# A change to a kernel

A Trainium2 kernel in raw Bass. Each change is traced through the code before it is run; then its result is given, and at the end why.

## The inputs

From the reference program:

~~~python
kernel_name = 'mk_prb_d2_jaxref_r8_b1c2cc'
~~~

The reference program's inputs, by name, type and shape:

~~~text
L0_attn_x: float32 [8, 256, 256]
L0_attn_W: float32 [256, 256]
L0_attn_lam_logit: float32 [4]
L0_attn_eta: float32 [4]
L0_attn_gamma: float32 [256]
L0_attn_beta: float32 [256]
L0_ffn_Wg: float32 [8, 256, 256]
L0_ffn_Wu: float32 [8, 256, 256]
L0_ffn_Wd: float32 [8, 256, 256]
L0_ffn_Ga: float32 [2, 256, 64]
L0_ffn_Gb: float32 [2, 64, 256]
L0_ffn_Ua: float32 [2, 256, 64]
L0_ffn_Ub: float32 [2, 64, 256]
L0_ffn_Da: float32 [2, 256, 64]
L0_ffn_Db: float32 [2, 64, 256]
L0_ffn_Wr: float32 [256, 8]
L0_ffn_temperature: float32 [1]
L1_attn_Wr: float32 [256, 256]
L1_attn_Wk: float32 [256, 256]
L1_attn_Wv: float32 [256, 256]
L1_attn_Wo: float32 [256, 256]
L1_attn_decay: float32 [256]
L1_attn_gn_weight: float32 [256]
L1_attn_gn_bias: float32 [256]
L1_ffn_gate_w: float32 [8, 256]
L1_ffn_expert_w: float32 [8, 256, 256]
L1_ffn_expert_b: float32 [8, 256]
~~~

## The kernel

This version passes the check below. Parts that the changes do not touch are left out, as marked.

~~~python
import math
from contextlib import ExitStack
import numpy as np
import concourse.bass as bass
from concourse import mybir
from concourse.alu_op_type import AluOpType as ALU
F32 = mybir.dt.float32
F32R = mybir.dt.float32r
I32 = mybir.dt.int32
U32 = mybir.dt.uint32
ACT = mybir.ActivationFunctionType
AX = mybir.AxisListType
P = 128
BATCH, TIME, D = 8, 256, 256
E = 8
RANK = 64
LORA = 6
KC = D // P
GB = 2
GT = GB * TIME
TILES = GT // P
GROUPS = BATCH // GB
LAST = GROUPS - 1
SCAN_AT = (5, 5, 5, 5)
NORM_AT = (4, 5, 5, 5)
REGION = LAST * GT
PIECES = 2 * LAST * GT // P + E - 1
SPARE = PIECES * P
UNITS = (PIECES + 1) // 2
UNIT_TILES = [range(2 * u, min(2 * u + 2, PIECES)) for u in range(UNITS)]
STAGES = 8
RINGS = 8
WIDE_UNITS = range(4, 9)
SCANS = 4
PAIRS = E // 2
JOBS = PAIRS * TILES
# ... lines 37 to 50 left out
WHERE = {name: n for n, name in enumerate(NAMES)}
MATS = len(NAMES)
WHOLE = slice(0, TILES)
LORA_NAMES = ("gate0", "up0", "gate1", "up1", "down0", "down1")
CHUNKS = ((0, 1), (1, 2), (2, 4), (4, 5), (5, 8), (8, 10), (10, 13), (13, 17), (17, 21), (21, 25), (25, 28),
          (28, 32), (32, 36), (36, 37))
CHUNK_OF = {n: c for c, (first, end) in enumerate(CHUNKS) for n in range(first, end)}
# ... lines 58 to 67 left out
        self.eng, self.sem, self.count = eng, sem, 0
# ... lines 69 to 72 left out
def build(nc, x, weights, lora_gu, lora_down, small, bias, gamma_row, beta_row, sorted_rows, returned, part, out):
    ctx = ExitStack()
    with ctx:
        def sb(name, shape, dt=F32):
            return ctx.enter_context(nc.sbuf_tensor(name, shape, dt))
        def sem(name):
            return ctx.enter_context(nc.semaphore(name))
# ... lines 80 to 103 left out
        rows = [sb(f"rows{n}", [P, TILES, D]) for n in range(2)]
        ln = sb("ln", [P, TILES, D])
        xT_hi = sb("xT_hi", [P, KC, GT], F32R)
        xT_lo = sb("xT_lo", [P, KC, GT], F32R)
        y_at = nc.sbuf_base
        sb("y_area", [P, 2, KC, GT])
        yT_hi = nc.alloc_sbuf_tensor_at("yT_hi", [P, KC, GT], F32R, offset=y_at)
        yT_lo = nc.alloc_sbuf_tensor_at("yT_lo", [P, KC, GT], F32R, offset=y_at + KC * GT * 4)
# ... lines 112 to 116 left out
        mid = sb("mid", [P, KC, GT])
        mid_hi = sb("mid_hi", [P, 2, KC, GT], F32R)
        mid_lo = sb("mid_lo", [P, 2, KC, GT], F32R)
        r_at = nc.sbuf_base
        r_half = sb("r_half", [P, GT])
        gatesT = nc.alloc_sbuf_tensor_at("gatesT", [BIAS_K, GT], F32R, offset=r_at)
# ... lines 123 to 131 left out
        base = sb("base", [P, E])
        row_gain = sb("row_gain", [P, TILES, 2])
        row_shift = sb("row_shift", [P, TILES, 2])
        def spent(name, cols):
            return w_raw[0:1, WHERE[name], cols]
        tile_id = spent("down2", slice(0, 32))
        passed = spent("down2", slice(32, 256)).rearrange("p (i e) -> p i e", e=E - 1)
        passed_tiles = spent("down2", slice(256, 480)).rearrange("p (i e) -> p i e", e=E - 1)
        filled = spent("down3", slice(0, E))
        ends = spent("down3", slice(E, 2 * E))
        ones = spent("down3", slice(2 * E, 3 * E))
        owner = spent("down3", slice(32, 64))
        start = spent("down3", slice(64, 96))
        owner_at = spent("down3", slice(128, 160)).bitcast(I32)
        rows_at = spent("down3", slice(160, 192)).bitcast(I32)
        to_row = w_raw[:, WHERE["down3"], 256:288].bitcast(U32)
        spare_row = w_raw[:, WHERE["down3"], 288:320]
        def over(label, tile_at, name, width, count=1):
            return nc.alloc_sbuf_tensor_at(label, [P, count * width], F32, offset=tile_at + WHERE[name] * KC * D * 4)
        PAIRS_AT = [(tile_at, first) for first in (2, 4) for tile_at in (w_hi_at, w_lo_at)]
        PAIRS_AT = [(tile_at, f"gate{first + n}") for tile_at, first in PAIRS_AT for n in range(2)]
        stage = [over(f"stage{n}", *PAIRS_AT[n], D + 1, 2)[:, :].rearrange("p (i d) -> p i d", i=2)
                 for n in range(STAGES)]
        pieceT_hi = [w_hi[:, WHERE[n], :, :].rearrange("p k (i s) -> p k i s", i=2) for n in ("down2", "down3")]
        pieceT_lo = [w_lo[:, WHERE[n], :, :].rearrange("p k (i s) -> p k i s", i=2) for n in ("down4", "down5")]
# ... lines 157 to 166 stand in the diff
        mv0 = sb("mv0", [P, TILES, 2])
        rstd0 = sb("rstd0", [P, TILES])
        shift0 = sb("shift0", [P, TILES])
        stats_h = sb("stats_h", [P, TILES, 6])
        mv_h = sb("mv_h", [P, TILES, 2])
        rstd_h = sb("rstd_h", [P, TILES])
        shift_h = sb("shift_h", [P, TILES])
        stats1 = sb("stats1", [P, TILES, 6])
        mv1 = sb("mv1", [P, TILES, 2])
        rstd1 = sb("rstd1", [P, TILES])
        stats_g = sb("stats_g", [P, GB, KC * 6])
        mv_g = sb("mv_g", [P, GB, 2])
        mean_g = sb("mean_g", [P, GB])
        spread_g = sb("spread_g", [P, GB])
        rstd_g = sb("rstd_g", [P, GB])
        gain_g = sb("gain_g", [P, KC, GB])
        shift_g = sb("shift_g", [P, KC, GB])
        newton = sb("newton", [P, 3, TILES])
        logit0 = sb("logit0", [P, TILES, E])
        th0 = sb("th0", [P, TILES, E])
        dist = sb("dist", [P, TILES, E])
        zone = sb("zone", [P, TILES, E])
        th_e = sb("th_e", [P, 2, TILES, E])
        den_e = sb("den_e", [P, 2, TILES, E])
        halves = den_e[:, :, :, :].rearrange("p a (u v) e -> p (a u) v e", v=2)
# ... lines 192 to 205 left out
        G0, U0, G1, U1, D0, D1, M0, M1 = [
            ctx.enter_context(nc.psum_tensor(n, [P, 512], F32))
            for n in ("G0", "U0", "G1", "U1", "D0", "D1", "M0", "M1")]
        GU = [G0, U0, G1, U1]
        DN = [D0, D1]
        MT = [M0, M1]
# ... lines 212 to 229 left out
        stored = sem("stored")
# ... lines 231 to 247 left out
        chain_back = sem("chain_back")
# ... lines 249 to 263 left out
        gu_ps = sem("gu_ps")
# ... lines 265 to 278 left out
        gates_ready = sem("gates_ready")
        gatesT_ps = sem("gatesT_ps")
        gatesT_ready = sem("gatesT_ready")
        rkv_ps = sem("rkv_ps")
        r_ready = sem("r_ready")
        att_out = sem("att_out")
        moments_ready = sem("moments_ready")
        moments_ps = sem("moments_ps")
        gain_ready = sem("gain_ready")
        normed = sem("normed")
        att_hi_ready = sem("att_hi_ready")
        att_lo_ready = sem("att_lo_ready")
        y_ps = sem("y_ps")
        y_added = sem("y_added")
        proj_ps = sem("proj_ps")
        result_ready = sem("result_ready")
        k_used = sem("k_used")
        v_used = sem("v_used")
        chosen_step = sem("chosen_step")
        rank_ps = sem("rank_ps")
        place_ready = sem("place_ready")
        slots_ready = sem("slots_ready")
        row_gain_ready = sem("row_gain_ready")
        weighted_ready = sem("weighted_ready")
        zero_made = sem("zero_made")
# ... lines 304 to 310 stand in the diff
        unit_T_ps = sem("unit_T_ps")
        unit_hi_ready = sem("unit_hi_ready")
        unit_lo_ready = sem("unit_lo_ready")
# ... lines 314 to 325 stand in the diff
            return tile[:, WHERE[name], k, cols]
        def load_x(eng, g, half):
            source = x[bass.ds(g * GT + half * 2 * P, 2 * P), :]
            eng.dma_start(rows[g % 2][:, 2 * half:2 * half + 2, :], source.rearrange("(t p) d -> p t d", p=P))\
                .then_inc(x_loaded[half], 16)
        def norm_source(g):
            return rows[g % 2] if g < 2 else ln
        def half_cols(h):
            return slice(h * TIME, (h + 1) * TIME)
        def per_batch(a):
            return a.rearrange("p (b t) -> p b t", b=GB)
        def att_of(g):
            return att if g < LAST else att_late
        def att_hi_of(g):
            return yT_hi if g < LAST else mid_hi[:, 1, :, :]
        def att_lo_of(g):
# ... lines 342 to 347 stand in the diff
            return (GU[2 + u % 2] if u in WIDE_UNITS else MT[u % 2]), DN[(u + 1) % 2]
        def logitT(layer):
            return weighted[1][0:2 * E, 2 * layer:2 * layer + 2, 0:D]
        def logit0_bank(g):
            return D0 if g else M0
        def logit1_bank(g):
            return D1 if g < LAST else U0
        def unit_loads(u):
            return 16 * sum(len(UNIT_TILES[n]) for n in range(u % STAGES, u + 1, STAGES))
        def stored_by(end, ring):
            return 16 * sum(len(UNIT_TILES[u]) for u in range(ring, end, RINGS))
        def halves_of(bank):
            return bank[:, :].rearrange("p (n d) -> p n d", n=2)
        block = ctx.enter_context(nc.Block())
        @block.sync
        def _(sp):
            def load_chunk(c):
                first, end = CHUNKS[c]
                sp.dma_start(w_raw[:, first:end, :], weights[:, first:end, :]).then_inc(chunk_loaded[c], 16)
            def load_gu(e):
                rows = slice(e * RANK, (e + 1) * RANK)
                sp.dma_start(gu_factors[rows, :, :], lora_gu[rows, :, :]).then_inc(lora_gu_loaded[e], 16)
            load_x(sp, 0, 0)
            for c in range(6):
                load_chunk(c)
            sp.dma_start(beta[:, :], beta_row[:, :].partition_broadcast(P)).then_inc(beta_loaded, 16)
            load_gu(0)
            load_chunk(6)
            load_gu(1)
            sp.dma_start(down_factors[:, :, :], lora_down[:, :, :]).then_inc(lora_down_loaded, 16)
            sp.wait_ge(bias_made, 1)
            for row in BIAS_ROWS:
                sp.dma_start(bias_raw[row:row + E, :], bias[:, :]).then_inc(bias_loaded, 16)
            for c in range(7, len(CHUNKS)):
                load_chunk(c)
            sp.wait_ge(xn_ready, 2)
            for half in range(2):
                load_x(sp, 1, half)
            sp.wait_ge(toep_made, 1)
            sp.dma_start(gamma[:, :], gamma_row[:, :].partition_broadcast(P)).then_inc(gamma_loaded, 16)
            sp.wait_ge(zero_made, 1)
# ... lines 389 to 405 stand in the diff
            _, at_row = nc.values_load_multi_w_load_instructions(
                rows_at[:, 0:PIECES], engines=[nc.sync.engine], min_val=0, max_val=E * REGION,
                skip_runtime_bounds_check_because="the table holds an expert's region and a block inside it")
            sp.wait_ge(scattered, at(LAST, 16 * 2 * TILES, 0))
            def load_unit(u):
                for i, n in enumerate(UNIT_TILES[u]):
                    sp.dma_start(stage[u % STAGES][:, i, :], sorted_rows[bass.ds(at_row[n], P), :])\
                        .then_inc(unit_loaded[u % STAGES], 16)
# ... lines 414 to 438 stand in the diff
            nc.gpsimd.iota(expert_id[:, :], pattern=[[1, E]], base=0, channel_multiplier=0,
                           allow_small_or_imprecise_dtypes=True).then_inc(const_made, 1)
            nc.gpsimd.memset(carry_gain[:, 0, :], 0.0).then_inc(const_made, 1)
            nc.gpsimd.memset(bias_raw[:, :], 0.0).then_inc(bias_made, 1)
            pool.wait_ge(const_made, 3)
            nc.gpsimd.affine_select(out=ident[:, :], in_=ident[:, :], compare_op=ALU.not_equal, fill=1.0,
                                    base=0, pattern=[[-1, P]], channel_multiplier=1).then_inc(const_made, 1)
            nc.gpsimd.affine_select(out=carry_gain[:, 0, :], in_=carry_gain[:, 0, :],
                                    compare_op=ALU.not_equal, fill=1.0, base=0, pattern=[[-1, TIME]],
                                    channel_multiplier=1).then_inc(const_made, 1)
            def add_beta(g):
                pool.wait_ge(xn_ready, at(g, 2, 2))
                pool.wait_ge(xn_act_ready, at(g, 2, 2))
                for half in range(2):
                    pool.wait_ge(x_loaded[half], at(g, 16, 16))
                for t in range(TILES):
                    last = nc.gpsimd.tensor_tensor(rows[g % 2][:, t, :], rows[g % 2][:, t, :], beta[:, :], ALU.add)
                last.then_inc(beta_added, 1)
            def split_low(first, end):
                for n in range(first, end):
                    pool.wait_ge(high_ready, n + 1)
                    flat = w_lo[:, n, :, :].rearrange("p k d -> p (k d)")
                    nc.gpsimd.tensor_tensor(flat, w_raw[:, n, :],
                                            w_hi[:, n, :, :].rearrange("p k d -> p (k d)").bitcast(F32),
                                            ALU.subtract).then_inc(pool_low_ready, 1)
# ... lines 464 to 473 left out
            for t in range(TILES):
                ins = nc.gpsimd.tensor_tensor(rows[0][:, t, :], rows[0][:, t, :], beta[:, :], ALU.add)
# ... lines 476 to 490 left out
            def scan_add(g):
# ... lines 492 to 496 left out
                for t in range(TILES):
# ... lines 498 to 500 left out
                    nc.gpsimd.tensor_tensor(rows[g % 2][:, t, :], rows[g % 2][:, t, :], scan_part[:, t, :], ALU.add)\
                        .then_inc(scan_added, 1)
            def att_low(g):
                for c in range(KC):
                    pool.wait_ge(att_hi_ready, at(g, KC, c + 1))
                    nc.gpsimd.tensor_tensor(per_batch(att_lo_of(g)[:, c, :]), att_of(g)[:, c, :, :],
                                            per_batch(att_hi_of(g)[:, c, :]).bitcast(F32), ALU.subtract)\
                        .then_inc(att_lo_ready, 1)
# ... lines 509 to 514 left out
                steps(nc.gpsimd.tensor_copy(chosen_ahead[:, 1, :], chosen[:, 0, :]))
                for t in range(1, TILES):
                    steps(nc.gpsimd.tensor_tensor(chosen_ahead[:, t + 1, :], chosen_ahead[:, t, :], chosen[:, t, :],
                                                  ALU.add))
            def number_tokens(g):
                pool.wait_ge(cleared, 16 * (E + 1))
                pool.wait_ge(scattered, at(g, 16 * 2 * TILES, 0))
                for j in range(2):
                    nc.gpsimd.iota(weighted[j][:, :, D], pattern=[[P, TILES]], base=SPARE + j * REGION + g * GT,
                                   channel_multiplier=1, allow_small_or_imprecise_dtypes=True)\
                        .then_inc(tokens_made, 1)
            def scatter(g):
                pool.wait_ge(slots_ready, g + 1)
                pool.wait_ge(tokens_made, 2 * (g + 1))
                for t in range(TILES):
                    for j in range(2):
                        pool.wait_ge(weighted_ready, at(g, 2 * TILES, 2 * t + j + 1))
                        q = g * TILES + t
                        nc.gpsimd.indirect_dma_start(sorted_rows[:, :],
                                                     bass.IndirectOffsetOnAxis(slots[:, q, j:j + 1], 0),
                                                     weighted[j][:, t, :], None).then_inc(scattered, 16)
            def return_rows(u):
                tiles = UNIT_TILES[u]
                pool.wait_ge(to_row_made, u + 1)
                pool.wait_ge(unit_evicted, u + 1)
# ... lines 540 to 559 stand in the diff
                    nc.gpsimd.iota(spare_row, pattern=[[P, 32]], base=0, channel_multiplier=1,
                                   allow_small_or_imprecise_dtypes=True).then_inc(ids_made, 1)
                scan_add(g)
                if 0 < g < LAST:
                    add_beta(g + 1)
                if g == 0:
                    add_beta(1)
                if g < LAST:
                    count_chosen(g)
                    number_tokens(g)
                    if g == LAST - 1:
                        pool.wait_ge(down_ps, at(LAST, 2 * E, 2))
                        nc.gpsimd.iota(tile_id, pattern=[[1, 32]], base=0, channel_multiplier=0,
                                       allow_small_or_imprecise_dtypes=True).then_inc(ids_made, 1)
                    scatter(g)
                    if g == 0:
                        split_low(WHERE["o"], FIRST_MATS)
                    att_low(g)
                    if g == 1:
# ... lines 579 to 591 stand in the diff
                n = WHERE[name]
                if n in VECTOR_LOW:
                    pe.wait_ge(vector_low_ready, VECTOR_LOW.index(n) + 1)
                else:
                    pe.wait_ge(pool_low_ready, POOL_LOW.index(n) + 1)
            def passes(out_ap, pairs, first=True, last=True):
                n = 0
                for a_hi, a_lo, b_hi, b_lo in pairs:
                    for a, b in ((a_hi, b_hi), (a_hi, b_lo), (a_lo, b_hi)):
                        ins = nc.tensor.matmul(out_ap, a, b, start=(first and n == 0),
                                               stop=(last and n == 3 * len(pairs) - 1))
                        n += 1
                return ins
            def lora(i):
                src, row = LORA_FACTORS[i]
                a, b = src[row:row + RANK, 2 * (i % 2), :], src[row:row + RANK, 2 * (i % 2) + 1, :]
                for k in range(KC):
                    ins = nc.tensor.matmul(LORA_PS[i][:, k * D:(k + 1) * D], a[:, k * P:(k + 1) * P], b,
                                           start=True, stop=True)
                ins.then_inc(lora_ps, 1)
            def transpose_x(g):
                for k in range(KC):
                    for t in range(TILES):
                        if k == 0:
                            if t < 2:
# ... lines 617 to 619 left out
                        ins = nc.tensor.transpose(MT[k][:, t * P:(t + 1) * P], ln[:, t, k * P:(k + 1) * P],
                                                  ident[:, :])
                    ins.then_inc(xT_ps, 1)
            def router_start(bank, layer, hi, lo, done):
                for n, (part, k) in enumerate([(part, k) for part in (hi, lo) for k in range(KC)]):
                    if layer and part is lo and k == 0:
                        pe.wait_ge(yT_lo_ready, done[1] * KC)
                    ins = nc.tensor.matmul(bank[0:2 * E, :], routers[:, layer, k, :, :].rearrange("p a e -> p (a e)"),
                                           part[:, k, :], start=n == 0, stop=n == 2 * KC - 1)
# ... lines 629 to 636 left out
            def scan_input(g):
                need("mix")
                for b in range(GB):
                    for half in range(2):
                        cols = slice((2 * b + half) * P, (2 * b + half + 1) * P)
                        ins = passes(MT[b][:, half * D:(half + 1) * D],
# ... lines 643 to 652 left out
            def first_gate_up():
                for up in range(2):
                    n = WHERE[NAMES[up]]
                    cols = slice(0, P)
# ... lines 657 to 667 left out
                    ins.then_inc(gu_ps, 1)
            def gate_up(g, e, chunks=range(KC), between=None):
                for q in [2 * c + up for c in chunks for up in range(2)]:
# ... lines 671 to 680 left out
                    passes(GU[q][:, :], [(w_at(w_hi, name, k, slice(c * P, (c + 1) * P)),
                                          w_at(w_lo, name, k, slice(c * P, (c + 1) * P)),
                                          xT_hi[:, k, :], xT_lo[:, k, :]) for k in range(KC)])\
                        .then_inc(gu_ps, 1)
            def down(g, e):
                need(f"down{ORDER[e]}")
                pe.wait_ge(mid_lo_ready, at(g, 2 * E, 2 * e + 2))
                for t in range(TILES):
# ... lines 689 to 692 left out
                    cols = slice(t * P, (t + 1) * P)
                    ins = passes(DN[t // 2][:, (t % 2) * D:(t % 2 + 1) * D],
# ... lines 695 to 698 left out
            def project_rkv_half(g, h):
                cols = half_cols(h)
                for name, bank in (("r", GU[2 * h]), ("k", GU[2 * h + 1]), ("v", DN[h])):
                    if name == "v":
                        pe.wait_ge(unit_evicted, WIDE_UNITS.stop - 1 + h)
                    for c in range(KC):
                        ins = passes(bank[:, half_cols(c)], [(w_at(w_hi, name, k, slice(c * P, (c + 1) * P)),
                                                              w_at(w_lo, name, k, slice(c * P, (c + 1) * P)),
# ... lines 707 to 709 left out
            def transpose_y(g):
                for t in range(TILES):
                    pe.wait_ge(yn_ready, at(g, TILES, t + 1))
                    for k in range(KC):
                        ins = nc.tensor.transpose(MT[k][:, t * P:(t + 1) * P], ln[:, t, k * P:(k + 1) * P],
# ... lines 715 to 752 left out
            def project_rkv(g, c, tiles=WHOLE):
                cols = slice(tiles.start * P, tiles.stop * P)
                for name, bank in (("r", GU[2 * c]), ("k", GU[2 * c + 1]), ("v", DN[c])):
# ... lines 756 to 761 left out
                    passes(bank[:, cols], [(w_at(w_hi, name, k, slice(c * P, (c + 1) * P)),
                                            w_at(w_lo, name, k, slice(c * P, (c + 1) * P)),
                                            yT_hi[:, k, cols], yT_lo[:, k, cols]) for k in range(KC)])\
                        .then_inc(rkv_ps, 1)
            def expert_pair(g, job):
                pair, t = job // TILES, job % TILES
                c = (job % 4) // 2
                if t == 0:
                    need(f"expert{2 * pair + 1}")
                bank = (GU + MT)[job % 6]
# ... lines 772 to 775 left out
                elif job > 5:
                    pe.wait_ge(y_added, job - 5)
                cols = slice(t * P, (t + 1) * P)
                first = WHERE[f"expert{2 * pair}"]
                passes(bank[:, :].rearrange("p (e d) -> p e d", e=2),
                       [(yT_hi[:, k, cols], yT_lo[:, k, cols],
                         w_hi[:, first:first + 2, k, :], w_lo[:, first:first + 2, k, :]) for k in range(KC)])\
                    .then_inc(y_ps, 1)
            def moments(g, step):
                pe.wait_ge(moments_ready, at(g, 2, step + 1))
                bank = late_banks(g)[1]
                src = mv_g[:, :, 0] if step == 0 else spread_g[:, :]
                nc.tensor.matmul(bank[:, 4 * step:4 * step + GB], mean_w, src, start=True, stop=True)\
                    .then_inc(moments_ps, 1)
            def transpose_gates(g):
                pe.wait_ge(gates_ready, at(g, 1, 1))
                if g < LAST:
                    pe.wait_ge(place_ready, g + 1)
                for t in range(TILES):
                    ins = nc.tensor.transpose(late_banks(g)[0][0:BIAS_K, t * P:(t + 1) * P], gates_wide[:, t, :],
                                              ident[:, :])
                ins.then_inc(gatesT_ps, 1)
            def project_o(g):
                need("o")
                pe.wait_ge(gain_ready, at(g, 1, 1))
                pe.wait_ge(gatesT_ready, at(g, 1, 1))
# ... lines 802 to 813 stand in the diff
            pe.wait_ge(const_made, 5)
            transpose_x(0)
            first_gate_up()
            gate_up(0, 0, [1])
            pe.wait_ge(routers_ready, 1)
            router_start(M0, 0, xT_hi, xT_lo, (logitT_ps[0], 1))
            def unit(u, owners):
                unit_transpose(u)
                if u:
                    unit_product(u - 1, owners)
            def load_owners(first, end):
                pe.wait_ge(table_ready, 1)
                _, some = nc.values_load_multi_w_load_instructions(
                    owner_at[:, first:end], engines=[nc.tensor.engine], min_val=WHERE["expert0"],
                    max_val=WHERE["expert0"] + E - 1,
                    skip_runtime_bounds_check_because="the table holds the number of one of the experts")
                return list(some)
            def group(g, nxt):
                owners = []
                for e in range(1, E):
                    gate_up(g, e, [0])
                    if g == 0 and e == 1:
                        router_end(M0, 0, 0)
                    if g == LAST and e == E - 1:
                        need(f"expert{E - 1}")
# ... lines 839 to 875 left out
                    if e == SCAN_AT[g]:
                        pe.wait_ge(lora_added, LORA)
                        if g:
                            pe.wait_ge(result_ready, at(g - 1, TILES, TILES))
# ... lines 880 to 903 left out
                else:
# ... lines 905 to 928 left out
                    for u in range(12, UNITS):
                        unit(u, owners)
                    unit_product(UNITS - 1, owners)
                    for job in range(JOBS):
                        expert_pair(g, job)
                        if job == 2:
                            pe.wait_ge(unit_evicted, UNITS)
# ... lines 936 to 941 left out
            for g in range(GROUPS):
                group(g, g + 1 if g < LAST else None)
        @block.scalar
        def _(act):
# ... lines 946 to 955 left out
            def x_high(g):
                for k in range(KC):
                    act.wait_ge(xT_ps, at(g, KC, k + 1))
                    copy(xT_hi[:, k, :], MT[k][:, :]).then_inc(xT_hi_ready, 1)
            def z_high(g):
                for b in range(GB):
                    act.wait_ge(z_ps, at(g, GB, b + 1))
                    copy(z_hi[:, :, b, :], halves_of(MT[b])).then_inc(z_hi_ready, 1)
            def silu(g, e, c, mid_used=True):
                act.wait_ge(gu_ps, at(g, 4 * E, 4 * e + 2 * c + 1))
# ... lines 966 to 985 left out
            def scan_norm(g):
                act.wait_ge(scan_stats_ready, at(g, 1, 1))
                for t in range(TILES):
                    nc.scalar.activation(scan_part[:, t, :], MT[t % 2][:, (t // 2) * D:(t // 2 + 1) * D],
# ... lines 990 to 1029 left out
            def weigh(g, tiles):
# ... lines 1031 to 1033 left out
                for t in tiles:
                    for j in range(2):
                        nc.scalar.activation(weighted[j][:, t, 0:D], rows[g % 2][:, t, :], ACT.Identity,
                                             scale=row_gain[:, t, j:j + 1], bias=row_shift[:, t, j:j + 1])\
                            .then_inc(weighted_ready, 1)
            def gates_out(g):
                act.wait_ge(gatesT_ps, at(g, 1, 1))
                copy(gatesT[:, :], late_banks(g)[0][0:BIAS_K, :]).then_inc(gatesT_ready, 1)
# ... lines 1042 to 1058 left out
            def unit_out(u):
                act.wait_ge(unit_ps, u + 1)
                if u >= RINGS:
                    act.wait_ge(made_stored[u % RINGS], stored_by(u, u % RINGS))
                n = len(UNIT_TILES[u])
                copy(made[u % RINGS][:, 0:n, :], unit_banks(u)[1][:, 0:n * D].rearrange("p (i d) -> p i d", i=n))\
# ... lines 1065 to 1069 left out
            def group(g, nxt):
# ... lines 1071 to 1106 left out
                def y_high():
                    for k in range(KC):
                        act.wait_ge(yT_ps, at(g, KC, k + 1))
                        copy(yT_hi[:, k, :], MT[k][:, :]).then_inc(yT_hi_ready, 1)
# ... lines 1111 to 1124 left out
                else:
# ... lines 1126 to 1138 left out
                    for u in range(12, UNITS):
                        unit(u)
                    unit_out(UNITS - 1)
# ... lines 1142 to 1146 left out
                    for t in range(TILES):
                        act.wait_ge(result_ready, at(g, TILES, t + 1))
                        act.dma_start(out[g * GT + t * P:g * GT + (t + 1) * P, :], rows[g % 2][:, t, :])\
                            .then_inc(stored, 16)
            for g in range(GROUPS):
                group(g, g + 1 if g < LAST else None)
        @block.vector
        def _(dve):
# ... lines 1155 to 1203 left out
            def x_low(g):
                for k in range(KC):
                    dve.wait_ge(xT_hi_ready, at(g, KC, k + 1))
                    low(xT_lo[:, k, :], MT[k][:, :], xT_hi[:, k, :]).then_inc(xT_lo_ready, 1)
            def z_low(g):
                for b in range(GB):
                    dve.wait_ge(z_hi_ready, at(g, GB, b + 1))
                    low(z_lo[:, :, b, :], halves_of(MT[b]), z_hi[:, :, b, :]).then_inc(z_lo_ready, 1)
            def scan_stats(g):
                dve.wait_ge(h_ps, at(g, 2, 2))
                norm_stats(scan, [MT[t % 2][:, (t // 2) * D:(t // 2 + 1) * D] for t in range(TILES)],
# ... lines 1215 to 1280 left out
            def mid_mul(g, e, chunks=range(KC)):
                for c in chunks:
                    dve.wait_ge(silu_ready, at(g, 2 * E, 2 * e + c + 1))
                    dve.wait_ge(gu_ps, at(g, 4 * E, 4 * e + 2 * c + 2))
# ... lines 1285 to 1290 left out
            def down_add(g, e, halves=range(2)):
                if e == (0 if g else FIRST_BETA):
                    dve.wait_ge(beta_added, at(g, 1, 1))
                for t in [2 * h + i for h in halves for i in range(2)]:
                    if t % 2 == 0:
                        dve.wait_ge(down_ps, at(g, 2 * E, 2 * e + t // 2 + 1))
                    ins = v.scalar_tensor_tensor(rows[g % 2][:, t, :], DN[t // 2][:, (t % 2) * D:(t % 2 + 1) * D],
                                                 weight0[:, t, ORDER[e]:ORDER[e] + 1], rows[g % 2][:, t, :],
# ... lines 1299 to 1301 left out
            def attention_half_start(g, h):
# ... lines 1303 to 1307 left out
                v.tensor_tensor(att_late[:, :, h, :], att_late[:, :, h, :],
                                DN[h][:, :].rearrange("p (c t) -> p c t", c=KC), ALU.mult).then_inc(v_used, 1)
# ... lines 1310 to 1323 left out
            def y_add(g, h):
# ... lines 1325 to 1327 left out
                for t in (2 * h, 2 * h + 1):
                    ins = v.bn_stats(stats1[:, t, :], rows[g % 2][:, t, :])
# ... lines 1330 to 1333 left out
            def y_out(g):
                for t in range(TILES):
                    v.tensor_scalar(ln[:, t, :], rows[g % 2][:, t, :], mv1[:, t, 0:1], rstd1[:, t:t + 1],
                                    ALU.subtract, ALU.mult).then_inc(yn_ready, 1)
            def y_low(g):
                for k in range(KC):
                    dve.wait_ge(yT_hi_ready, at(g, KC, k + 1))
                    low(yT_lo[:, k, :], MT[k][:, :], yT_hi[:, k, :]).then_inc(yT_lo_ready, 1)
# ... lines 1342 to 1373 left out
            def make_table():
# ... lines 1375 to 1378 left out
                setup(v.scalar_tensor_tensor(filled, only, -float(REGION), base[0:1, :], ALU.mult, ALU.add))
# ... lines 1380 to 1391 left out
                setup(v.scalar_tensor_tensor(start, owner, float(REGION), start, ALU.mult, ALU.add))
                setup(v.tensor_scalar(rows_at, start, float(E * REGION), None, ALU.min))
# ... lines 1394 to 1417 left out
            def attention_start(g, c):
# ... lines 1419 to 1424 left out
                v.tensor_tensor(att[:, c, :, :], att[:, c, :, :],
                                DN[c][:, :].rearrange("p (b t) -> p b t", b=GB), ALU.mult).then_inc(v_used, 1)
# ... lines 1427 to 1445 left out
            def moments_middle(g):
                dve.wait_ge(moments_ps, at(g, 2, 1))
                back(v.tensor_copy(mean_g[:, :], late_banks(g)[1][:, 0:GB]))
                back(v.tensor_tensor(spread_g[:, :], mv_g[:, :, 0], mean_g[:, :], ALU.subtract))
                back(v.tensor_tensor(spread_g[:, :], spread_g[:, :], spread_g[:, :], ALU.mult))
                v.tensor_tensor(spread_g[:, :], spread_g[:, :], mv_g[:, :, 1], ALU.add)\
                    .then_inc(moments_ready, 1)
            def moments_end(g):
                dve.wait_ge(moments_ps, at(g, 2, 2))
                rsqrt(back, rstd_g[:, :], late_banks(g)[1][:, 4:4 + GB], 4 * GN_EPS, GB)
                back(v.tensor_tensor(gain_g[:, :, :], norm_w.unsqueeze(2).broadcast_to([P, KC, GB]),
                                     rstd_g[:, :].unsqueeze(1).broadcast_to([P, KC, GB]), ALU.mult))
                back(v.tensor_tensor(shift_g[:, :, :], gain_g[:, :, :],
                                     mean_g[:, :].unsqueeze(1).broadcast_to([P, KC, GB]), ALU.mult))
                v.tensor_tensor(shift_g[:, :, :], norm_b.unsqueeze(2).broadcast_to([P, KC, GB]),
                                shift_g[:, :, :], ALU.subtract).then_inc(gain_ready, 1)
            def pair_add(g, job):
                pair, t = job // TILES, job % TILES
                dve.wait_ge(y_ps, job + 1)
                for i in range(2):
                    if i:
                        back(ins)
                    ins = v.scalar_tensor_tensor(rows[g % 2][:, t, :], (GU + MT)[job % 6][:, i * D:(i + 1) * D],
                                                 gates[:, t, 2 * pair + i:2 * pair + i + 1], rows[g % 2][:, t, :],
                                                 ALU.mult, ALU.add)
                ins.then_inc(y_added, 1)
            def result(g):
                if g < LAST:
                    dve.wait_ge(weighted_ready, at(g, 2 * TILES, 2 * TILES))
# ... lines 1475 to 1484 stand in the diff
                    dve.wait_ge(lam_tanh, 1)
                    dve.wait_ge(const_made, 5)
                    setup(v.tensor_scalar(lam[:, 0, :], lam[:, 0, :], 0.5, 0.5, ALU.mult, ALU.add))
                unit, run = carry_gain[:, 0, :], carry_gain[:, 1, :]
                for k in scans:
                    setup(v.tensor_tensor_scan(run, lam[:, 0, k:k + 1].broadcast_to([P, TIME]), unit, 0.0,
                                               ALU.mult, ALU.add))
                    setup(v.scalar_tensor_tensor(gamma[:, :], run, lam[:, 1, k:k + 1],
                                                 gamma[:, :] if k else unit, ALU.mult, ALU.add))
                if SCANS - 1 not in scans:
                    v.memset(carrier[:, :], 0.0).then_inc(powers_made, 1)
                else:
                    setup(v.tensor_copy(toep_hi[:, :], gamma[:, :]))
                    low(toep_lo[:, :], gamma[:, :], toep_hi[:, :]).then_inc(toep_made, 1)
            def make_carry_gain(c):
                if c == 0:
                    dve.wait_ge(toep_made, 1)
                    dve.wait_ge(decay_tanh, 1)
                    setup(v.tensor_scalar(decay, decay, 0.5, 0.5, ALU.mult, ALU.add))
                    setup(v.tensor_scalar(decay, decay, 1e-7, None, ALU.max))
                p = carry_gain[:, c, :]
                d = decay[:, c:c + 1].broadcast_to([P, TIME - 1])
                setup(v.memset(p[:, 0:1], 1.0))
                setup(v.tensor_tensor_scan(p[:, 1:TIME], d, d, 1.0, ALU.mult, ALU.min))
                setup(v.tensor_scalar(p, p, 1e10, 1.0, ALU.mult, ALU.min))
            def split_routers():
                dve.wait_ge(small_loaded, 16)
                setup(v.reciprocal(inv_temp[:, :], temp))
                hi, lo = [routers[:, :, :, part, :].rearrange("p n k e -> p (n k) e") for part in range(2)]
# ... lines 1514 to 1527 left out
            setup(v.tensor_scalar(base[:, :], expert_id[:, :], float(REGION), None, ALU.mult))
# ... lines 1529 to 1542 left out
            def group(g, nxt, first=False):
                for e in range(1, E):
                    late = g == LAST and e == E - 1
                    if not (first and e == 1):
# ... lines 1547 to 1549 left out
                        if first and e in (3, 4, 5):
                            add_lora(2 * e - 6)
                            add_lora(2 * e - 5)
                        if first and e == NORM_AT[g]:
# ... lines 1554 to 1573 left out
                    if first and e == 1:
# ... lines 1575 to 1581 left out
                    if first and e == 3:
# ... lines 1583 to 1595 left out
                    if e == NORM_AT[g] and nxt is not None:
                        x_norm(nxt, stats if first else x_stats(nxt))
                    if g == LAST and e == 4:
                        make_table()
                    if first and e in (5, 6):
# ... lines 1601 to 1617 left out
                else:
# ... lines 1619 to 1638 left out
                    for u in range(13, UNITS):
# ... lines 1640 to 1644 left out
                    for job in range(JOBS):
# ... lines 1646 to 1651 left out
            for g in range(GROUPS):
                group(g, g + 1 if g < LAST else None, first=g == 0)
def kernel(L0_attn_x, L0_attn_W, L0_attn_lam_logit, L0_attn_eta, L0_attn_gamma, L0_attn_beta, L0_ffn_Wg,
# ... lines 1655 to 1667 left out
    def factors(pairs):
        return np.stack([m for first, second in pairs for m in (a(first).T, a(second))], axis=1)
    lora_gu = np.concatenate([factors([(a(L0_ffn_Ga)[e], a(L0_ffn_Gb)[e]), (a(L0_ffn_Ua)[e], a(L0_ffn_Ub)[e])])
                              for e in range(2)], axis=0)
    lora_down = factors([(a(L0_ffn_Da)[e], a(L0_ffn_Db)[e]) for e in range(2)])
    router = np.stack([a(L0_ffn_Wr).reshape(KC, P, E), a(L1_ffn_gate_w).T.reshape(KC, P, E)]).transpose(2, 0, 1, 3)
    channel = np.stack([a(L1_attn_decay), a(L1_attn_gn_weight), a(L1_attn_gn_bias)]).reshape(3, KC, P)\
        .transpose(2, 0, 1)
    rows = np.concatenate([a(L0_attn_lam_logit).reshape(-1), a(L0_attn_eta).reshape(-1),
                           a(L0_ffn_temperature).reshape(-1)])
    small = np.concatenate([router.reshape(P, -1), np.broadcast_to(rows, (P, rows.size)), channel.reshape(P, -1)],
                           axis=1)
    arrays = {
        "x": a(L0_attn_x).reshape(BATCH * TIME, D),
        "weights": weights,
        "lora_gu": lora_gu,
        "lora_down": lora_down,
        "small": small,
        "bias": a(L1_ffn_expert_b),
        "gamma_row": a(L0_attn_gamma).reshape(1, D),
        "beta_row": a(L0_attn_beta).reshape(1, D),
    }
    arrays = {k: np.ascontiguousarray(v) for k, v in arrays.items()}
    nc = bacc.Bacc("TRN2", target_bir_lowering=False, num_devices=1, dynamic_dma_scratch_size=4096)
    args = [nc.dram_tensor(k, v.shape, mybir.dt.from_np(v.dtype), kind="ExternalInput").ap()
            for k, v in arrays.items()]
# ... lines 1694 to 1700 stand in the diff
~~~

## The check

Each version is built for the chip and then run in the instruction-level simulator with its race detector on. The run must end, and the outputs must be finite and agree with the reference within bounds. A version can fail by a data race, a semaphore race, a deadlock, NaN or inf, wrong values, a read of memory that it has not written, or a refusal by the build. The simulator fills memory that was never written with NaN and refuses most reads of bytes that still belong to an earlier tile. The race detector takes semaphore waits and drains, with what follows from them, as order. Queue order serves between TensorE's matmuls and transposes, except in the row-tile case below; on another engine it does not order a compute instruction's write after an earlier compute instruction's read, whatever the distance. It also counts as data races, when nothing orders them, two engines on one PSUM bank and 32-partition quadrant, reads included; two matmuls from different row tiles of one tiling mode into one bank and quadrant; and two Pool instructions in which different Q7 cores both read or both write the same 16 partitions, the cores being counted from each operand's start partition. A wait on an engine's compute instruction covers its earlier compute instructions. Most reads of SBUF or PSUM bytes last written under another tensor's name are refused, padding included.

## Change 1, to the kernel above

~~~diff
--- before.py
+++ after.py
@@ -157,10 +157,7 @@
         made = [over(f"made_{n}", w_hi_at, n, D, 2)[:, :].rearrange("p (i d) -> p i d", i=2)
                 for n in ("down4", "down5", "gate6", "up6", "down6", "gate7", "up7", "down7")]
         sums_of = [over(f"sums_{n}", w_lo_at, n, D, TILES)[:, :].rearrange("p (t d) -> p t d", t=TILES)
-                   for n in ("gate6", "gate7")]
-        sums_of.append(rows[(LAST - 1) % 2][:, :, :])
-        fetched = [[over(f"fetched{g}{j}", *PAIRS_AT[2 * g + j], D, TILES)[:, :].rearrange("p (t d) -> p t d", t=TILES)
-                    for j in range(2)] for g in range(LAST)]
+                   for n in ("gate6", "gate7", "gate0")]
         att = ln[:, :, :].rearrange("p (c b) t -> p c b t", c=KC)
         att_late = ln[:, :, :].rearrange("p (b c) t -> p c b t", c=KC)
         stats0 = sb("stats0", [P, TILES, 6])
@@ -304,7 +301,7 @@
         cleared = sem("cleared")
         scattered = sem("scattered")
         part_stored = sem("part_stored")
-        part_loaded = sem("part_loaded")
+        part_loaded = [sem(f"part_loaded{g}") for g in range(LAST)]
         ids_made = sem("ids_made")
         table_ready = sem("table_ready")
         unit_loaded = [sem(f"unit_loaded{n}") for n in range(STAGES)]
@@ -314,12 +311,10 @@
         unit_ps = sem("unit_ps")
         unit_evicted = sem("unit_evicted")
         made_stored = [sem(f"made_stored{n}") for n in range(RINGS)]
-        fetched_rows = [sem(f"fetched_rows{n}") for n in range(LAST)]
+        joined = [sem(f"joined{g}") for g in range(LAST)]
         tokens_made = sem("tokens_made")
         to_row_made = sem("to_row_made")
         norm_x_loaded = [sem(f"norm_x_loaded{h}") for h in range(2)]
-        first_added = sem("first_added")
-        summed = sem("summed")
         def at(g, per, n):
             return g * per + n
         def w_at(tile, name, k, cols=slice(0, D)):
@@ -342,6 +337,10 @@
             return yT_lo if g < LAST else mid_lo[:, 1, :, :]
         def late_banks(g):
             return MT if g < LAST else DN
+        def proj_at(g, t):
+            if g < LAST:
+                return MT[t // 2][:, (t % 2) * D:(t % 2 + 1) * D]
+            return (DN + MT)[t][:, 0:D]
         def unit_banks(u):
             if u < WIDE_UNITS.start:
                 return MT
@@ -389,17 +388,19 @@
             for e in range(E + 1):
                 empty = sorted_rows[e * REGION:min((e + 1) * REGION, E * REGION + P), :].rearrange("(n p) d -> p n d", p=P)
                 sp.dma_start(empty, weighted[0][:, 0:1, :].broadcast_to([P, empty.shape[1], D + 1])).then_inc(cleared, 16)
+            def store_part(g):
+                for t in range(TILES):
+                    sp.wait_ge(result_ready, at(g, TILES, t + 1))
+                    sp.dma_start(part[g * GT + t * P:g * GT + (t + 1) * P, :], rows[g % 2][:, t, :])\
+                        .then_inc(part_stored, 16)
+                sp.wait_ge(part_stored, at(g, 16 * TILES, 16 * TILES))
             for g in range(2):
                 sp.wait_ge(att_lo_ready, at(g, KC, KC))
                 for half in range(2):
                     source = x[(g + 2) * GT + half * 2 * P:(g + 2) * GT + (half + 1) * 2 * P, :]
                     sp.dma_start(ln[:, 2 * half:2 * half + 2, :], source.rearrange("(t p) d -> p t d", p=P))\
                         .then_inc(norm_x_loaded[half], 16)
-                for t in range(TILES):
-                    sp.wait_ge(result_ready, at(g, TILES, t + 1))
-                    sp.dma_start(part[g * GT + t * P:g * GT + (t + 1) * P, :], rows[g % 2][:, t, :])\
-                        .then_inc(part_stored, 16)
-                sp.wait_ge(part_stored, at(g, 16 * TILES, 16 * TILES))
+                store_part(g)
                 for half in range(2):
                     load_x(sp, g + 2, half)
             sp.wait_ge(table_ready, 1)
@@ -414,25 +415,24 @@
             for u in range(STAGES):
                 sp.wait_ge(gu_ps, at(LAST, 4 * E, 8 if u < STAGES // 2 else 16))
                 load_unit(u)
+            def load_part(g):
+                sp.dma_start(sums_of[g], part[g * GT:(g + 1) * GT, :].rearrange("(p t) d -> p t d", t=TILES))\
+                    .then_inc(part_loaded[g], 16)
             sp.wait_ge(gu_ps, at(LAST, 4 * E, 24))
-            for g in range(2):
-                sp.dma_start(sums_of[g], part[g * GT:(g + 1) * GT, :].rearrange("(t p) d -> p t d", p=P))\
-                    .then_inc(part_loaded, 16)
+            for g in range(LAST - 1):
+                load_part(g)
+            store_part(LAST - 1)
+            sp.wait_ge(gu_ps, at(LAST, 4 * E, 28))
+            load_part(LAST - 1)
             for u in range(STAGES, UNITS):
                 sp.wait_ge(unit_T_ps, u - STAGES + 1)
                 sp.wait_ge(to_row_made, u - STAGES + 1)
                 load_unit(u)
-            for n in range(RINGS):
-                sp.wait_ge(made_stored[n], stored_by(UNITS, n))
             for g in range(LAST):
-                for j in range(2):
-                    first = SPARE + j * REGION + g * GT
-                    source = returned[first:first + GT, :]
-                    sp.dma_start(fetched[g][j], source.rearrange("(t p) d -> p t d", p=P)).then_inc(fetched_rows[g], 16)
-            for n in range(LAST * TILES):
-                sp.wait_ge(summed, n // 2 + 1)
-                sp.dma_start(out[n * P:(n + 1) * P, :], sums_of[n // TILES][:, n % TILES, :]).then_inc(stored, 16)
-            sp.wait_ge(stored, 16 * TILES * GROUPS)
+                sp.wait_ge(joined[g], 16 * 2)
+                sp.dma_start(out[g * GT:(g + 1) * GT, :].rearrange("(p t) d -> p t d", t=TILES), sums_of[g])\
+                    .then_inc(stored, 16)
+            sp.wait_ge(stored, 16 * (LAST + TILES))
         @block.gpsimd
         def _(pool):
             nc.gpsimd.memset(ident[:, :], 0.0).then_inc(const_made, 1)
@@ -540,20 +540,10 @@
                 for i, n in enumerate(tiles):
                     nc.gpsimd.indirect_dma_start(returned[:, :], bass.IndirectOffsetOnAxis(to_row[:, n:n + 1], 0),
                                                  made[u % RINGS][:, i, :], None).then_inc(made_stored[u % RINGS], 16)
-            def add_first(n):
-                g, pair = n // 2, slice(2 * (n % 2), 2 * (n % 2) + 2)
-                pool.wait_ge(fetched_rows[g], 16 * 2)
-                nc.gpsimd.tensor_tensor(fetched[g][0][:, pair, :], fetched[g][0][:, pair, :], fetched[g][1][:, pair, :],
-                                        ALU.add).then_inc(first_added, 1)
-            def add_second(n):
-                g, pair = n // 2, slice(2 * (n % 2), 2 * (n % 2) + 2)
-                pool.wait_ge(first_added, n + 1)
-                if g < LAST - 1:
-                    pool.wait_ge(part_loaded, 16 * 2)
-                else:
-                    pool.wait_ge(result_ready, at(LAST - 1, TILES, TILES))
-                nc.gpsimd.tensor_tensor(sums_of[g][:, pair, :], sums_of[g][:, pair, :], fetched[g][0][:, pair, :],
-                                        ALU.add).then_inc(summed, 1)
+            def join(g, j):
+                first = SPARE + j * REGION + g * GT
+                nc.gpsimd.dma_start(sums_of[g], returned[first:first + GT, :].rearrange("(p t) d -> p t d", t=TILES),
+                                    accum_op=ALU.add).then_inc(joined[g], 16)
             for g in range(GROUPS):
                 if g == LAST:
                     pool.wait_ge(down_ps, at(LAST, 2 * E, 4))
@@ -579,13 +569,15 @@
                         split_low(FIRST_MATS, MATS)
             for u in range(UNITS):
                 return_rows(u)
-            for n in range(2 * LAST):
-                add_first(n)
-                if n == 1:
-                    att_low(LAST)
-                if n:
-                    add_second(n - 1)
-            add_second(2 * LAST - 1)
+            for n in range(RINGS):
+                pool.wait_ge(made_stored[n], stored_by(UNITS, n))
+            for g in range(LAST):
+                pool.wait_ge(part_loaded[g], 16)
+                join(g, 0)
+            att_low(LAST)
+            for g in range(LAST):
+                pool.wait_ge(joined[g], 16)
+                join(g, 1)
         @block.tensor
         def _(pe):
             def need(name):
@@ -802,12 +794,13 @@
                 pe.wait_ge(att_lo_ready, at(g, KC, KC))
                 for t in range(TILES):
                     cols = slice(t * P, (t + 1) * P)
-                    o = late_banks(g)[t // 2][:, (t % 2) * D:(t % 2 + 1) * D]
+                    o = proj_at(g, t)
+                    if g == LAST and t >= 2:
+                        pe.wait_ge(y_added, JOBS - 7 + t)
                     nc.tensor.matmul(o, gatesT[:, cols], bias_w[:, :], start=True, stop=False)
                     ins = passes(o, [(att_hi_of(g)[:, k, cols], att_lo_of(g)[:, k, cols], w_at(w_hi, "o", k),
                                       w_at(w_lo, "o", k)) for k in range(KC)], first=False)
-                    if t % 2:
-                        ins.then_inc(proj_ps, 1)
+                    ins.then_inc(proj_ps, 1)
             pe.wait_ge(warm_made, 1)
             for _ in range(WARMUPS):
                 nc.tensor.matmul(D1[:, :], xT_lo[:, 0, 0:P], xT_lo[:, 0, :], start=True, stop=True)
@@ -1475,10 +1468,9 @@
                 else:
                     dve.wait_ge(y_added, JOBS)
                 for t in range(TILES):
-                    if t % 2 == 0:
-                        dve.wait_ge(proj_ps, at(g, 2, t // 2 + 1))
-                    v.tensor_tensor(rows[g % 2][:, t, :], rows[g % 2][:, t, :],
-                                    late_banks(g)[t // 2][:, (t % 2) * D:(t % 2 + 1) * D], ALU.add)\
+                    if g == LAST or t % 2 == 0:
+                        dve.wait_ge(proj_ps, at(g, TILES, t + 1 if g == LAST else t + 2))
+                    v.tensor_tensor(rows[g % 2][:, t, :], rows[g % 2][:, t, :], proj_at(g, t), ALU.add)\
                         .then_inc(result_ready, 1)
             def make_scan_matrix(scans):
                 if 0 in scans:
@@ -1694,7 +1686,7 @@
     out = nc.dram_tensor("out", (BATCH * TIME, D), F32, kind="ExternalOutput").ap()
     sorted_rows = nc.dram_tensor("sorted_rows", (E * REGION + P, D + 1), F32).ap()
     returned = nc.dram_tensor("returned", (SPARE + 2 * REGION, D), F32).ap()
-    part = nc.dram_tensor("part", (2 * GT, D), F32).ap()
+    part = nc.dram_tensor("part", (REGION, D), F32).ap()
     build(nc, *args, sorted_rows, returned, part, out)
     r = run_bass_kernel_spmd(nc, [arrays], core_ids=[0])
     return r.results[0]["out"].reshape(BATCH, TIME, D)
~~~

### Trace

1. The hunks in order.
   - `sums_of` gains a `sums_gate0` overlay of `w_lo` in place of `rows[0]`, and the `fetched` overlays go.
   - `part_loaded` becomes three semaphores. `joined[g]` replaces `fetched_rows`, and `first_added` and `summed` go.
   - `proj_at` is new: halves of MT for g<3, and D0, D1, M0, M1 for g=3.
   - SP gets `store_part`, now also for g=2, and `load_part` in "(p t)" order. It waits on `gu_ps` 28 and stores `out` once per group.
   - Pool gets `join`, an accumulating DMA, in place of two adds, and `att_low(LAST)` moves.
   - PE increments `proj_ps` per tile and gains waits on `y_added`. DVE's `proj_ps` counts follow.
   - DRAM `part` grows to REGION rows.

2. Does `sums_gate0` overwrite weights still needed? Its width is 4·256·4 = 4096 B, while one matrix is 2·256·4 = 2048 B, so it covers gate0 and the next name. NAMES and ORDER are left out. The stages over gate2/gate3 load after `gu_ps` 8, those over gate4/gate5 after 16, and gate6/gate7 after 24. With four increments per expert, experts 2 to 7 take places 0 to 5, so 0 and 1 take places 6 and 7. `add_lora(2 * e - 6)` starts at e=3 with gate0 and up0, which fits expert 0 at place 6. Its fourth increment is 28, or 96+28 = 124 overall. The load is behind `sp.wait_ge(gu_ps, at(LAST, 4 * E, 28))`. The Trainium skill says matmuls complete in program order, so all of place 6's reads are over. That up0 follows gate0 rests on the pair pattern the other experts show; no printed line contradicts it.

3. Are the bytes read under the name that wrote them? `load_part(2)` fills all 4096 B of every partition of `sums_gate0`, the joins accumulate into the same view, and the out DMA reads it. The other overlays placed by `over` are stages on gate2 to gate5, `sums_of` on gate6 and gate7, and `made` in `w_hi`; pieceT_lo is on down4 and down5. None is on gate0 in `w_lo`.

4. Does group 2's part arrive in order? `store_part(2)` waits on `result_ready` 9, 10, 11, 12 and writes `part` rows 1024–1535; `part` now has 1536 rows. `part_stored` was waited on to 64 and 128 by the earlier calls, so 192 needs all four new DMAs. `load_part(2)` is issued after that wait on the same sequencer. Groups 0 and 1 were stored and waited for long before. Group 3 uses `rows[1]`, and the last `load_x(sp, 3, half)` fills `rows[1]`, so `rows[0]` is not rewritten beneath the store.

5. Can the added SP waits form a cycle? UNITS = (31+1)/2 = 16, and units 8 to 15 load only after `gu_ps` 28 and group 2's store. A deadlock would need PE to run unit 8 before place 6's gate/up finishes. The PE lines that place units 0 to 11 are left out. What is printed: units 4 to 8 take GU[2 + u%2] and a DN bank for the product, banks that gate/up and down occupy throughout the experts. `need(f"expert{E - 1}")` stands at e=7, after `gate_up(g, 7, [0])`, which follows place 6 entirely. Unit 8 comes after units 4 to 7, so the wait for 28 precedes it on this evidence. `result_ready` 12 belongs to group 2, and PE itself waits for it at e=5 of group 3. No cycle shows.

6. Are the joins legal and ordered? The Trainium skill says accumulation during DMA is for GpSimd's queue only, and `join` is issued there, DRAM to SBUF, fp32 both sides, 128 partitions outermost. The skill warns that an accumulate reads its destination and writes it later, so each must wait for the earlier DMA. `join(g, 0)` follows `pool.wait_ge(part_loaded[g], 16)`; `join(g, 1)` follows `pool.wait_ge(joined[g], 16)`; the out DMA follows `sp.wait_ge(joined[g], 16 * 2)`. The second increment is issued only after the first is seen, so neither wait can be met by a mixture.

7. Are `returned` rows complete before the joins? Pool waits for `made_stored[n]` at `stored_by(UNITS, n)` for all eight rings. Ring 0 holds units 0 and 8: 16·4 = 64. Ring 7 holds units 7 and 15, and unit 15 has one tile: 16·3 = 48. Those are full totals. Rows start at SPARE + j·REGION + g·GT, the token numbers made by `number_tokens`, the rows the removed fetch also read.

8. Does "(p t)" mix tokens? `part` is stored as row t·128+p, in natural token order. `returned` is in token order too. Both reads and the `out` write put token 4p+t at partition p, slot t. For token 5 that is p=1, t=1 in all three. This closes.

9. Does moving `att_low(LAST)` block anything? It now follows three first joins, which need all units stored and the parts loaded. PE runs the units before the expert pairs, and SP's loads do not wait on the last group's `att_lo_ready`. `project_o` waits for it, with no path back.

10. Are the projection banks free? t=0 starts D0, which held the transposed gates; `gatesT_ready` covers ACT's read. t=1 starts D1, which held the moments; `gain_ready` follows DVE's reads. t=2 takes M0 and t=3 takes M1. `(GU + MT)[job % 6]` gives M0 to jobs 4 and 10, and M1 to 5 and 11. The wait is 16−7+2 = 11 for t=2, which includes job 10, and 12 for t=3, which includes job 11. Jobs 12 to 15 use GU[0..3]. Each tile has a bank to itself, so `start=True` clears no neighbour's partial sum. A cycle would need `project_o` before job 11 in PE's order. Its call is among the left-out lines; the printed loop reaches the jobs with no dependence on it.

11. Do the `proj_ps` counts agree? Each group adds 4. For g=0, t=0 waits for 2 and t=2 for 4; both halves of an MT bank are then written before DVE reads it. For g=2 the values are 10 and 12. For g=3 they are 13, 14, 15, 16, one per bank, so DVE reading D0 while PE writes D1 is no bank conflict. A left-out wait on `proj_ps` with the old count would be met early; none is printed.

12. Does the final store count? SP adds three DMAs, ACT four on `stored`: 16·(3+4) = 112 = `16 * (LAST + TILES)`. `part_loaded[g]` gets one 16 each and is waited for at 16. Nothing printed still uses a removed name. SBUF does not grow.

13. The riskiest new access is the second accumulate into `sums_of[g]`, closed by `pool.wait_ge(joined[g], 16)`. Next is the `sums_gate0` load, closed by the wait for 28 with the expert order inferred in step 2. The residue is the left-out placement of early units and of `project_o`, where a deadlock would arise, and any unseen `proj_ps` wait. The printed lines show no fault, so the forecast is a pass.

Verdict before the run: it passes the check (chance of passing: 84 in 100).

### Result

The version passed the check. It also gave the right result on a Trainium2 chip.

## Why change 1 passed

A near version failed with a data race:

~~~text
PsumBankConflict: PSUM bank conflict (core 0): PE WRITE(M0) and the earlier DVE READ(M0) both use PSUM bank 6, partitions 0-31, and nothing orders them: the earlier instruction is DVE instruction #1044 and engine PE is only synchronized with DVE instructions through #1042.
[cut]
~~~

From that version to this one:

~~~diff
--- before.py
+++ after.py
@@ -797,5 +797,5 @@
                     o = proj_at(g, t)
                     if g == LAST and t >= 2:
-                        pe.wait_ge(y_added, JOBS - 8 + t)
+                        pe.wait_ge(y_added, JOBS - 7 + t)
                     nc.tensor.matmul(o, gatesT[:, cols], bias_w[:, :], start=True, stop=False)
                     ins = passes(o, [(att_hi_of(g)[:, k, cols], att_lo_of(g)[:, k, cols], w_at(w_hi, "o", k),
~~~

For the last group `proj_at` returns `(DN + MT)[t][:, 0:D]`, so tiles 2 and 3 write M0 and M1. The expert pairs also use those banks: `(GU + MT)[job % 6]` gives M0 to jobs 4 and 10, and M1 to jobs 5 and 11. `pair_add` reads them on DVE and increments `y_added` once per job.

The version holds by `pe.wait_ge(y_added, JOBS - 7 + t)`. JOBS is 16, so tile 2 waits for 11, which includes job 10, and tile 3 waits for 12, which includes job 11. Jobs 12 to 15 use the GU banks.

The near version's `JOBS - 8 + t` gives 10 and 11, one job short for each tile. Its message names PE writing M0 after an earlier DVE read of M0. Each job has two DVE reads, so synchronization through #1042 with the read at #1044 fits job 9 finished and job 10's second read uncovered; the job numbers are likely, as the message does not print them. A conflict on M1 by tile 3 would follow from the same count; not run.

The rule is in the message and in the Trainium skill's PSUM page: two engines must be kept apart per bank and 32-partition quadrant.

The trace in hindsight. The forecast was right. Step 10 decided it: it recounted jobs 10 and 11 against the waits 11 and 12, which is exactly what the near version gets wrong, although step 13 ranked the second accumulate and the `sums_gate0` load as riskier. Steps 2 and 5 rested on an inferred expert order and on left-out PE lines, and steps 10 and 11 on the unseen call of `project_o` and unseen waits on `proj_ps`. The pass settles, for the simulator, the doubts on early reuse of gate0, on a cycle through the unit loads and on stale counts. The correct result on the chip is a separate observation and does not prove each ordering there.

To carry over. When a change moves an output into PSUM banks that an earlier rotation of jobs still uses, find the last job on each bank by the modulus, and check that the writer's wait counts that job's final read by the other engine.
